# A change to a kernel

A Trainium2 kernel in raw Bass. Each change is traced through the code before it is run; then its result is given, and at the end why.

## The inputs

The reference program's inputs, by name, type and shape:

~~~text
L0_attn_x: float32 [8, 512, 128]
L0_ffn_gate_weight: float32 [64, 128]
L0_ffn_e_bias: float32 [64]
L0_ffn_w1: float32 [64, 64, 128]
L0_ffn_w2: float32 [64, 128, 64]
L0_ffn_w3: float32 [64, 64, 128]
L0_ffn_shared_gate: float32 [128, 128]
L0_ffn_shared_up: float32 [128, 128]
L0_ffn_shared_down: float32 [128, 128]
~~~

## The kernel

This version passes the check below. Parts that the changes do not touch are left out, as marked.

~~~python
from contextlib import ExitStack
import concourse.bass as bass
from concourse import mybir
ALU = mybir.AluOpType
ACT = mybir.ActivationFunctionType
AX = mybir.AxisListType
F32 = mybir.dt.float32
BF16 = mybir.dt.bfloat16
I32 = mybir.dt.int32
U32 = mybir.dt.uint32
P = 128
BATCHES, TOKENS, DIM = 8, 512, 128
HEADS = 16
HD = DIM // HEADS
TILES = TOKENS // P
# ... lines 16 to 20 left out
EXPERTS, TOP, GROUPS, TOP_GROUPS = 64, 8, 8, 4
PER_GROUP = EXPERTS // GROUPS
CAP = 128
SLOTS = EXPERTS * CAP
# ... lines 25 to 28 left out
REC = DIM + EXPERTS + 1
W_COL, TOK_COL = DIM, DIM + EXPERTS
# ... lines 31 to 52 left out
PHASES = {"prologue": ["mean"], "first": PREP_JOBS, "mid": list(SLOT_OF), "last": POST_JOBS, "epilogue": POST_JOBS}
RUNS = {"prologue": 1, "first": 1, "mid": BATCHES - 2, "last": 1, "epilogue": 1}
PREP_STEPS = ["high", "rest", "middle", "low", "r24", "r40", "l0", "l24", "l40",
              "square", "norms", "largest", "slow", "neg_small", "shift"]
POST_STEPS = (["y"] + [f"stats{i}" for i in range(4)] + [f"moments{i}" for i in range(4)]
# ... lines 58 to 61 left out
              + ["mask", "maskb", "wsel", "wsum", "wsum2", "wrec", "recw",
                 "kept", "room", "key"] + [f"slots{i}" for i in range(4)] + ["index"])
# ... lines 64 to 66 left out
def post_norm_block(nc, x, gate_w, e_bias, w1, w2, w3, s_gate, s_up, s_down, out):
    with ExitStack() as ctx:
        def sb(name, shape, dt=F32):
            return ctx.enter_context(nc.sbuf_tensor(name, shape, dt))
        def psum(name, shape, dt=F32):
            return ctx.enter_context(nc.psum_tensor(name, shape, dt))
        def sem(name):
            return ctx.enter_context(nc.semaphore(name))
        records = nc.dram_tensor("records", (SLOTS, REC), F32, kind="Internal").ap()
        sums = [nc.dram_tensor(f"sums{j}", (ACC_ROWS, DIM), F32, kind="Internal").ap() for j in range(SUMS)]
# ... lines 77 to 88 left out
        blank = sb("blank", [P, REC])
# ... lines 90 to 95 left out
        X = sb("X", [P, BATCHES * TILES * DIM])
        V = sb("V", [P, TILES, HEADS, VCOLS])
        centred = sb("centred", [P, 3, TILES * DIM])
        xc, rest, square = (centred[:, k, :] for k in range(3))
        norms = sb("norms", [P, TILES * HEADS])
        largest = sb("largest", [P, 1])
        largest_all = sb("largest_all", [P, 1])
        slow_flag = sb("slow_flag", [P, BATCHES], I32)
        neg_small = sb("neg_small", [P, 1])
        shift = sb("shift", [P, BATCHES])
        shift_now = sb("shift_now", [P, 1])
        AK = sb("AK", [P, TILES, HEADS, HEAD_ROWS], BF16)
        AQ = sb("AQ", [P, TILES, HEADS, HEAD_ROWS], BF16)
        LR = sb("LR", [P, HEADS // 2, 2, TOKENS], BF16)
        E = large[:, EXPERTS * P:].rearrange("p (u i k t) -> p u i k t", u=2, i=QUAD, k=2)
        OT = sb("OT", [P, TOKENS])
        rden = sb("rden", [P, TILES, QUAD])
        O = sb("O", [P, TILES, DIM])
        row_max = sb("row_max", [P, HEADS, TILES])
        row_rest = sb("row_rest", [P, HEADS, TILES])
        stats = sb("stats", [P, TILES, 6])
        moments = sb("moments", [P, TILES, 2])
        log_v = sb("log_v", [P, TILES])
        rstd0 = sb("rstd0", [P, TILES])
        veps = sb("veps", [P, TILES])
        r2 = sb("r2", [P, TILES])
        rstd = sb("rstd", [P, TILES])
        x1 = sb("x1", [P, TILES, DIM])
        x1T = sb("x1T", [P, TOKENS])
        eg = sb("eg", [P, TOKENS])
        sg = sb("sg", [P, TOKENS])
        hT = sb("hT", [P, TOKENS])
        el = sb("el", [P, TILES * EXPERTS])
        scores = sb("scores", [P, TILES * EXPERTS])
        sfc = sb("sfc", [P, TILES * EXPERTS])
        hi4 = sb("hi4", [P, 32, 4])
        lo4 = sb("lo4", [P, 32, 4])
        hi2 = sb("hi2", [P, 32, 2])
        t2 = sb("t2", [P, 32, 2])
        u2 = sb("u2", [P, 32, 2])
        lo2 = sb("lo2", [P, 32, 2])
        hi1 = sb("hi1", [P, 32])
        t1 = sb("t1", [P, 32])
        u1 = sb("u1", [P, 32])
        lo1 = sb("lo1", [P, 32])
        gs = sb("gs", [P, TILES, GROUPS])
        ge = sb("ge", [P, TILES, GROUPS, GROUPS])
        gt = sb("gt", [P, TILES, GROUPS, GROUPS])
        rank = sb("rank", [P, TILES * GROUPS])
        keep = sb("keep", [P, TILES * GROUPS])
        tmp = sb("tmp", [P, TILES * EXPERTS])
        top = sb("top", [P, TILES, 8])
        left = sb("left", [P, TILES * EXPERTS])
        mask = sb("mask", [P, TILES * EXPERTS])
        mask_b = sb("mask_b", [P, TILES, EXPERTS], BF16)
        wsel = sb("wsel", [P, TILES * EXPERTS])
        wsum = sb("wsum", [P, TILES])
        count = sb("count", [P, EXPERTS])
        pos = sb("pos", [P, TILES * EXPERTS])
# ... lines 155 to 164 stand in the diff
        slots_flat = X[:, 0:4 * GROUP_OF * REC]
        slots_in = X[:, 0:4 * GROUP_OF * REC].rearrange("p (s r) -> p s r", s=4)
        eh = X[:, 4 * GROUP_OF * REC:4 * GROUP_OF * REC + 2 * GROUP_OF * FF].rearrange(
            "p (s i f) -> p s i f", s=2, i=GROUP_OF)
        xeT = free_f32[:, 0:2 * GROUP_OF * CAP].rearrange("p (s c) -> p s c", s=2)
        h = free_f32[:, 8 * CAP:8 * CAP + 8 * FF].rearrange("p (s f) -> p s f", s=2)
        ehT = free_f32[:, 8 * CAP + 8 * FF:12 * CAP + 8 * FF].rearrange("p (s c) -> p s c", s=2)
        ye = centred[:, 0:2, :].rearrange("p s (i d) -> p s i d", i=GROUP_OF)
        weight = sb("weight", [P, 4, GROUP_OF])
        number = sb("number", [P, 4, GROUP_OF])
        target = sb("target", [P, 2, GROUP_OF], U32)
        last_stats = sb("last_stats", [P, 2, TILES, 6])
        last_moments = sb("last_moments", [P, 2, TILES, 2])
        last_log = sb("last_log", [P, 2, TILES])
        last_rstd0 = sb("last_rstd0", [P, 2, TILES])
        last_rstd = sb("last_rstd", [P, 2, TILES])
        last_offset = sb("last_offset", [P, 2, TILES])
        minus_mean = sb("minus_mean", [P, TILES])
        last_veps = sb("last_veps", [P, TILES])
        last_r2 = sb("last_r2", [P, TILES])
        def y(q, i):
            return large[:, bass.ds(q * SUMS * TILES * DIM + i * DIM, DIM)]
        def part(q, j):
            return large[:, bass.ds((q * SUMS + j) * TILES * DIM, TILES * DIM)]
        normed = AQ[:, :, :, :].rearrange("p a b c -> p (a b c)").bitcast(F32).rearrange("p (s t) -> p s t", s=4)
        S = psum("S", [P, 4, 512])
        PV = [psum(f"PV{o}", [P, 512]) for o in range(2)]
        M = [psum(f"M{o}", [P, 512]) for o in range(2)]
        Mb = [m[:, :].bitcast(BF16) for m in M]
        setup = sem("setup")
        constants = sem("constants")
        x_loaded = sem("x_loaded")
        small_loaded = sem("small_loaded")
        small_turned = sem("small_turned")
        small_ready = sem("small_ready")
        weights_loaded = sem("weights_loaded")
        records_blank = sem("records_blank")
        dram_blank = sem("dram_blank")
        written = [sem(f"written{o}") for o in range(2)]
        read = [sem(f"read{o}") for o in range(2)]
        prep = sem("prep")
        all_reduced = sem("all_reduced")
        scored = sem("scored")
        exp_done = sem("exp_done")
        unit_weighed = sem("unit_weighed")
        quad_copied = sem("quad_copied")
        quad_turned = sem("quad_turned")
        banks_clear = sem("banks_clear")
        first_turned = sem("first_turned")
        first_taken = [sem(f"first_taken{o}") for o in range(2)]
        pv_recip = sem("pv_recip")
        pv_read = sem("pv_read")
        v_built = sem("v_built")
        shift_taken = sem("shift_taken")
        row_scored = sem("row_scored")
        row_read = sem("row_read")
        row_parts = sem("row_parts")
# ... lines 222 to 228 stand in the diff
        x_turned = sem("x_turned")
        x_copied = sem("x_copied")
        up_done = sem("up_done")
        exp_up = sem("exp_up")
        silu = sem("silu")
        sigmoid = sem("sigmoid")
        h_turned = sem("h_turned")
        h_copied = sem("h_copied")
        down_done = sem("down_done")
        weighted = sem("weighted")
        taken = sem("taken")
        added = [sem(f"added{j}") for j in range(SUMS)]
        parts_loaded = [sem(f"parts_loaded{j}") for j in range(2)]
        halved = sem("halved")
        summed = sem("summed")
        last_scaled = sem("last_scaled")
        normed_done = sem("normed_done")
        act_fin = sem("act_fin")
        stored = [sem(f"stored{j}") for j in range(2)]
        carrier = sem("carrier")
        block = ctx.enter_context(nc.Block())
        def wait(eng, s, value):
            if isinstance(value, int):
                if value > 0:
                    eng.wait_ge(s, value)
            else:
                eng.wait_ge(s, value)
                eng.sem_inc(carrier, 1)
        class Steps:
            def __init__(self, eng, s, names, base):
                self.eng, self.s, self.names, self.base, self.order = eng, s, names, base, 0
            def step(self, name, ins):
                assert self.names[self.order] == name, (self.names[self.order], name)
                self.order += 1
                ins.then_inc(self.s, 1)
            def after(self, name):
                wait_next(self.eng, self.s, self.base + self.names.index(name) + 1)
            def after_alone(self, name):
                wait(self.eng, self.s, self.base + self.names.index(name) + 1)
        def wait_next(eng, s, value):
            if not isinstance(value, int) or value > 0:
                eng.wait_ge(s, value)
        def jobs_before(phase, b, bank):
            n = 0
            for name, jobs in PHASES.items():
                here = sum(BANK[j] == bank for j in jobs)
                if name == phase:
                    return n + (here * (b - 1) if name == "mid" else 0)
                n += here * RUNS[name]
        def job(phase, b, name):
            bank = BANK[name]
            here = [j for j in PHASES[phase] if BANK[j] == bank]
            return bank, jobs_before(phase, b, bank) + here.index(name)
        epilogue_end = [jobs_before("epilogue", 0, o) + sum(BANK[j] == o for j in POST_JOBS) for o in range(2)]
        def prep_at(q, step):
            return q * len(PREP_STEPS) + PREP_STEPS.index(step) + 1
        def post_at(p, step):
            return p * len(POST_STEPS) + POST_STEPS.index(step) + 1
        def act_post_at(p, step):
            return p * len(ACT_POST_STEPS) + ACT_POST_STEPS.index(step) + 1
        def sum_at(q, step):
            return q * len(SUM_STEPS) + SUM_STEPS.index(step) + 1
        def scale_at(q, step):
            return q * len(SCALE_STEPS) + SCALE_STEPS.index(step) + 1
        def tokens_of(t, q, i=0, n=TILES):
            return t[:, bass.ds(q * TILES * DIM + i * DIM, n * DIM)]
        def loads_of(s, u):
            return 4 * (s - u % 4) + 16
# ... lines 297 to 306 stand in the diff
        @block.sync
        def _(sp):
            for q in range(BATCHES):
                if q > 0:
                    sp.wait_ge(x_loaded, 16 * q)
                sp.dma_start(tokens_of(X, q).rearrange("p (i d) -> p i d", i=TILES),
                             x[q].rearrange("(i p) d -> p i d", p=P)).then_inc(x_loaded, 16)
                if q == 0:
                    sp.dma_start(small_w[0:EXPERTS, 0, :], gate_w).then_inc(small_loaded, 16)
                    sp.dma_start(small_w[:, 1, :], s_gate).then_inc(small_loaded, 16)
                    sp.dma_start(small_w[:, 2, :], s_up).then_inc(small_loaded, 16)
                    sp.dma_start(small_w[:, 3, :], s_down).then_inc(small_loaded, 16)
                    sp.dma_start(bias[:, :], e_bias.rearrange("(a e) -> a e", a=1).to_broadcast([P, EXPERTS])
                                 ).then_inc(small_loaded, 16)
            sp.wait_ge(setup, SETUP)
            sp.wait_ge(small_ready, 3)
            sp.dma_start(records.rearrange("(e c) r -> c e r", c=CAP),
                         blank[:, :].unsqueeze(1).to_broadcast([P, EXPERTS, REC])).then_inc(records_blank, 16)
            for j in range(SUMS):
                sp.dma_start(sums[j].rearrange("(p r) d -> p r d", p=P),
                             blank[:, 0:DIM].unsqueeze(1).to_broadcast([P, ACC_ROWS // P, DIM])
                             ).then_inc(dram_blank, 16)
            sp.dma_start(w13[0:FF, :, :], w1.rearrange("e f h -> f e h")).then_inc(weights_loaded, 16)
            sp.dma_start(w13[FF:P, :, :], w3.rearrange("e f h -> f e h")).then_inc(weights_loaded, 16)
            sp.dma_start(w2n[:, :, :], w2.rearrange("e h f -> h e f")).then_inc(weights_loaded, 16)
            sp.wait_ge(scattered, 16 * BATCHES * TILES * TOP)
            def load_slots(s, u):
                if not isinstance(s, int) or s >= 4:
                    wait(sp, x_turned, s - 3)
                    wait(sp, taken, s - 3)
                sp.dma_start(slots_in[:, u, :].rearrange("p (i r) -> p i r", i=GROUP_OF),
                             records[bass.ds(s * GROUP_OF * CAP, GROUP_OF * CAP), :].rearrange("(i c) r -> c i r", c=CAP)
                             ).then_inc(slots_loaded[u], 16)
            for s in range(4):
                load_slots(s, s)
            with sp.Fori(1, STEPS // 4) as r:
                for u in range(4):
                    load_slots(4 * r + u, u)
            for j in range(SUMS):
                sp.wait_ge(added[j], 16 * STEPS)
            def load_parts(q, even, u):
                if not isinstance(q, int) or q >= 2:
                    wait(sp, parts_loaded[u], 8 * SUMS * even)
                for j in range(SUMS):
                    sp.dma_start(part(q, j).rearrange("p (i d) -> p i d", i=TILES),
                                 sums[j][bass.ds(q * TOKENS, TOKENS), :].rearrange("(i p) d -> p i d", p=P)
                                 ).then_inc(parts_loaded[u], 16)
            def store(q, u):
                wait(sp, normed_done, q + 1)
                sp.dma_start(out[bass.ds(q, 1)].rearrange("a (i p) d -> p (a i) d", p=P),
                             normed[:, u, :].rearrange("p (i d) -> p i d", i=TILES)).then_inc(stored[u], 16)
            for u in range(2):
                load_parts(u, 0, u)
            with sp.Fori(1, BATCHES // 2) as r:
                for u in range(2):
                    load_parts(2 * r + u, 2 * r, u)
            with sp.Fori(0, BATCHES // 2) as r:
                for u in range(2):
                    store(2 * r + u, u)
            for u in range(2):
                sp.wait_ge(stored[u], 16 * BATCHES // 2)
        @block.gpsimd
        def _(pool):
            def fill(t, value):
                nc.gpsimd.memset(t, value).then_inc(setup, 1)
            fill(mean_w[:, :], 1.0 / TOKENS)
            fill(ident[:, :], 0.0)
            fill(ident_b[:, :], 0.0)
            fill(ones_b[:, :], 1.0)
            fill(before_b[:, :], 1.0)
            fill(lower[:, :, :], 1.0)
            fill(AQ[:, :, :, ROWS:HEAD_ROWS], 0.0)
            fill(AK[:, :, :, ROWS:ROWS + PARTS], 1.0)
            fill(AK[:, :, :, ROWS + PARTS:HEAD_ROWS], 0.0)
            fill(V[:, :, :, HD:VCOLS], 1.0)
            fill(count[:, :], 0.0)
            fill(eps[:, :], NORM_EPS)
            fill(blank[:, 0:TOK_COL], 0.0)
            nc.gpsimd.iota(slot_base_i[:, :], [[-CAP, EXPERTS]], base=SLOTS, channel_multiplier=0).then_inc(setup, 1)
            nc.gpsimd.iota(token_i[:, :], [[P, TILES]], base=0, channel_multiplier=1).then_inc(setup, 1)
            nc.gpsimd.iota(blank_i[:, :], [[0, 1]], base=ALL_TOKENS, channel_multiplier=1).then_inc(setup, 1)
            pool.wait_ge(setup, SETUP)
            for t in (ident, ident_b):
                nc.gpsimd.affine_select(out=t[:, :], in_=t[:, :], compare_op=ALU.not_equal, fill=1.0, base=0,
                                        pattern=[[-1, P]], channel_multiplier=1).then_inc(constants, 1)
            nc.gpsimd.affine_select(out=before_b[:, :], in_=before_b[:, :], compare_op=ALU.is_gt, fill=0.0, base=0,
                                    pattern=[[1, P]], channel_multiplier=-1).then_inc(constants, 1)
            nc.gpsimd.affine_select(out=lower[:, :, :], in_=lower[:, :, :], compare_op=ALU.is_gt, fill=0.0, base=0,
                                    pattern=[[1, GROUPS], [-1, GROUPS]], channel_multiplier=0).then_inc(constants, 1)
            def reduce_all(q):
                wait(pool, prep, prep_at(q, "largest"))
                nc.gpsimd.partition_all_reduce(largest_all[:, :], largest[:, :], P, bass.bass_isa.ReduceOp.max
                                               ).then_inc(all_reduced, 1)
# ... lines 400 to 405 stand in the diff
                wait(pool, record, 3 * p + 3)
                nc.gpsimd.tensor_scalar(token[:, :], token[:, :], float(TOKENS), None, ALU.add).then_inc(record, 1)
                wait(pool, record, 3 * p + 4)
                wait(pool, post, post_at(p, "index"))
                for i in range(TILES):
                    for k in range(TOP):
# ... lines 412 to 431 stand in the diff
            pool.wait_ge(dram_blank, 16 * SUMS)
            def add_rows(s, u):
                wait(pool, weighted, s + 1)
                for j in range(SUMS):
                    if not isinstance(s, int) or s >= 1:
                        wait(pool, added[j], 16 * s)
                    pool.indirect_dma_start(
                        sums[j], bass.IndirectOffsetOnAxis(ap=target[:, u, j:j + 1], axis=0),
                        ye[:, u, j, :], None, bounds_check=ACC_ROWS - 1, oob_is_err=True,
                        compute_op=ALU.add).then_inc(added[j], 16)
            for s in range(2):
                add_rows(s, s)
            with pool.Fori(1, STEPS // 2) as r:
                for u in range(2):
                    add_rows(2 * r + u, u)
            def scales(q, u):
                g = nc.gpsimd
                t = Steps(pool, last_scaled, SCALE_STEPS, q * len(SCALE_STEPS))
                wait(pool, summed, sum_at(q, "moments3"))
                if not isinstance(q, int) or q >= 1:
                    wait(pool, last_scaled, scale_at(q - 1, "offset"))
                if not isinstance(q, int) or q >= 2:
                    wait(pool, normed_done, q - 1)
                t.step("minus_mean", g.tensor_scalar(minus_mean[:, :], last_moments[:, u, :, 0], -1.0, None, ALU.mult))
                t.step("veps", g.tensor_scalar(last_veps[:, :], last_moments[:, u, :, 1], NORM_EPS, None, ALU.add))
                wait(pool, act_fin, 2 * q + 2)
                t.step("r2", g.tensor_tensor(last_r2[:, :], last_rstd0[:, u, :], last_rstd0[:, u, :], ALU.mult))
                t.after("r2")
                t.step("vr2", g.tensor_tensor(last_r2[:, :], last_r2[:, :], last_veps[:, :], ALU.mult))
                t.after_alone("vr2")
                t.step("corr", g.tensor_scalar(last_r2[:, :], last_r2[:, :], -0.5, 1.5, ALU.mult, ALU.add))
                t.after("corr")
                t.step("rstd", g.tensor_tensor(last_rstd[:, u, :], last_r2[:, :], last_rstd0[:, u, :], ALU.mult))
                t.after("rstd")
                t.step("offset", g.tensor_tensor(last_offset[:, u, :], minus_mean[:, :], last_rstd[:, u, :], ALU.mult))
            for u in range(2):
                scales(u, u)
            with pool.Fori(1, BATCHES // 2) as r:
                for u in range(2):
                    scales(2 * r + u, u)
        @block.tensor
        def _(pe):
            def begin(phase, b, name):
                bank, n = job(phase, b, name)
                wait_next(pe, read[bank], n)
                return bank
            def mean(phase, b, q):
                wait_next(pe, x_loaded, 16 * (q + 1))
                m = begin(phase, b, "mean")
                for i in range(TILES):
                    mm = pe.matmul(M[m][:, 0:DIM], mean_w[:, :], tokens_of(X, q, i, 1), start=i == 0, stop=i == TILES - 1)
                mm.then_inc(written[m], 1)
            def turn_into(bank, j):
                for side, A in enumerate((AK, AQ)):
# ... lines 486 to 494 left out
            def xt(phase, b, p):
                wait_next(pe, post, post_at(p, "x1_3"))
                m = begin(phase, b, "xt")
                for i in range(TILES):
                    mm = pe.transpose(M[m][:, i * P:(i + 1) * P], x1[:, i, :], ident[:, :])
# ... lines 500 to 516 left out
            def down(phase, b, p):
# ... lines 518 to 520 left out
                for i in range(TILES):
                    mm = pe.matmul(M[m][:, i * DIM:(i + 1) * DIM], hT[:, i * P:(i + 1) * P], small_T[:, 3, :],
# ... lines 523 to 574 left out
            def row_maxima(phase, b):
# ... lines 576 to 598 left out
                with pe.Else():
                    pe.sem_inc(row_scored, 24)
# ... lines 601 to 659 left out
            def turn_x(s, u):
# ... lines 661 to 663 left out
                for i in range(GROUP_OF):
                    mm = pe.transpose(S[:, u % 2, i * CAP:(i + 1) * CAP], slots_in[:, u % 4, i * REC:i * REC + DIM],
# ... lines 666 to 682 left out
            def down_step(s, u):
                wait_next(pe, h_copied, s + 1)
                for r in range(2):
                    mm = pe.matmul(M[u % 2][:, 2 * r * DIM:(2 * r + 2) * DIM], ehT[:, u % 2, r * CAP:(r + 1) * CAP],
                                   w2bd_flat[:, bass.ds((2 * s + r) * 2 * DIM, 2 * DIM)], start=True, stop=True)
# ... lines 688 to 708 left out
            with pe.Fori(2, STEPS // 4) as r:
# ... lines 710 to 714 left out
        def _(act):
# ... lines 716 to 720 left out
            def copy_x1T(phase, b):
                bank, n = job(phase, b, "xt")
                wait_next(act, written[bank], n + 1)
                nc.scalar.copy(x1T[:, :], M[bank][:, :]).then_inc(read[bank], 1)
# ... lines 725 to 738 left out
            def build_v(b, lo, hi):
                nc.scalar.copy(V[:, :, lo:hi, 0:HD], tokens_of(X, b).rearrange("p (i h d) -> p i h d", i=TILES, h=HEADS)
                               [:, :, lo:hi, :]).then_inc(v_built, 1)
            def take_turned(phase, b, j):
                bank, n = job(phase, b, f"lr{j}")
                wait(act, written[bank], n + 1)
                nc.scalar.copy(LR[:, j, :, :].rearrange("p a t -> p (a t)"), Mb[bank]).then_inc(read[bank], 1)
            def copy_quad(b, g):
                wait_next(act, unit_weighed, UNITS * b + 2 * g + 2)
                if not isinstance(b, int) or b > 0 or g > 0:
                    wait_next(act, quad_turned, QUADS * b + g)
                nc.scalar.copy(OT[:, :], PV[g % 2][:, :]).then_inc(quad_copied, 1)
            def batch(phase, b):
                wait(act, exp_done, b * CHUNKS)
                wait(act, prep, prep_at(b, "shift"))
                nc.scalar.copy(shift_now[:, :], shift[:, bass.ds(b, 1)]).then_inc(shift_taken, 1)
                wait(act, shift_taken, b + 1)
                for slot in range(SLOTS_PER_BATCH):
                    u = slot // 2
                    for i in range(2 * (slot % 2), 2 * (slot % 2) + 2):
                        n = QUAD * u + i
                        if i == 0 and (u >= 2 or not isinstance(b, int) or b > 0):
                            wait(act, unit_weighed, b * UNITS + u - 1)
                        wait_next(act, scored, b * CHUNKS + n + 1)
                        nc.scalar.activation(E[:, u % 2, 2 * (i // 2):2 * (i // 2) + 2, i % 2, :],
                                             S[:, 2 * (n % 2):2 * (n % 2) + 2, :], ACT.Exp,
                                             bias=shift_now[:, :]).then_inc(exp_done, 1)
                        if i % 2 == 0:
                            for g in range(QUADS - 1):
                                if slot == COPY_SLOT[g]:
                                    copy_quad(b, g)
                            if slot == COPY_SLOT[QUADS - 1] and phase != "first":
                                copy_quad(b - 1, QUADS - 1)
                    if slot == 0:
                        wait(act, x_loaded, 16 * (b + 1))
                        if not isinstance(b, int) or b > 0:
                            wait(act, unit_weighed, b * UNITS - 1)
                        build_v(b, 0, HEADS - QUAD)
                    if slot == 2:
                        wait(act, unit_weighed, b * UNITS)
                        build_v(b, HEADS - QUAD, HEADS)
                    if phase != "last":
                        for j, at in ACT_TAKES.items():
                            if slot == at:
                                take_turned(phase, b, j)
                    if phase != "first":
                        if slot == EXP_SLOT:
                            exp_logits(phase, b, b - 1)
                            exp_gate(phase, b, b - 1)
                        if slot == X1T_SLOT:
                            copy_x1T(phase, b)
                        if slot == NORM_SLOT:
                            norm_start(b - 1)
                        if slot == SIGMOID_SLOT:
                            gate_sigmoid(b - 1)
            nc.scalar.preload_act_table_set("natural_log_exp_and_others")
            act.wait_ge(setup, SETUP)
            act.wait_ge(banks_clear, 2)
            for j in range(1, HEADS // 2, 2):
                act.wait_ge(first_turned, j + 1)
                nc.scalar.copy(LR[:, j, :, :].rearrange("p a t -> p (a t)"), S[:, j % 4, :].bitcast(BF16)
                               ).then_inc(first_taken[1], 1)
            iterations(act, batch)
            copy_quad(BATCHES - 1, QUADS - 1)
# ... lines 803 to 809 stand in the diff
            for n in range(1, WEIGHT_JOBS, 2):
                act.wait_ge(written[1], epilogue_end[1] + n // 2 + 1)
                if n < EXPERTS // 4:
                    nc.scalar.copy(w13[:, 4 * n:4 * n + 4, :], M[1][:, :].rearrange("p (a c) -> p a c", a=4)
                                   ).then_inc(read[1], 1)
                else:
                    r = 4 * (n - EXPERTS // 4)
                    act.wait_ge(w2_cleared, 1)
                    src = M[1][:, :].rearrange("p (a c) -> p a c", a=4)
                    nc.scalar.copy(w2bd[0:FF, r:r + 4, 0:DIM], src[0:FF, :, :])
                    nc.scalar.copy(w2bd[FF:P, r:r + 4, DIM:2 * DIM], src[FF:P, :, :]).then_inc(read[1], 1)
            def copy_x(s, u):
                wait_next(act, x_turned, s + 1)
                if not isinstance(s, int) or s >= 2:
                    wait_next(act, up_done, s - 1)
                nc.scalar.copy(xeT[:, u % 2, :], S[:, u % 2, :]).then_inc(x_copied, 1)
            def exp_step(s, u):
                wait_next(act, up_done, s + 1)
                if not isinstance(s, int) or s >= 2:
                    wait_next(act, silu, 3 * s - 3)
                e = eh[:, u % 2, :, :]
                nc.scalar.activation(e, S[:, 2 + u % 2, :].rearrange("p (i c) -> p i c", i=GROUP_OF)[:, :, 0:FF],
                                     ACT.Exp, scale=-1.0).then_inc(exp_up, 1)
            def sigmoid_step(s, u):
                e = eh[:, u % 2, :, :]
                wait_next(act, silu, 3 * s + 1)
                nc.scalar.activation(e, e, ACT.Ln).then_inc(sigmoid, 1)
                wait_next(act, sigmoid, 2 * s + 1)
                nc.scalar.activation(e, e, ACT.Exp, scale=-1.0).then_inc(sigmoid, 1)
            def step(s, u):
                whole = not isinstance(s, int)
                if whole or s < STEPS:
                    copy_x(s, u)
                if whole or 0 <= s - 1 < STEPS:
                    exp_step(s - 1, u - 1)
                    sigmoid_step(s - 1, u - 1)
            step(0, 0)
            step(1, 1)
            with act.Fori(1, STEPS // 2) as r:
                for u in range(2):
                    step(2 * r + u, u + 2)
            step(STEPS, STEPS)
            def last_rsqrt(q, u):
                wait_next(act, summed, sum_at(q, "moments3"))
                nc.scalar.activation(last_log[:, u, :], last_moments[:, u, :, 1], ACT.Ln, bias=eps[:, :]
                                     ).then_inc(act_fin, 1)
                wait_next(act, act_fin, 2 * q + 1)
                nc.scalar.activation(last_rstd0[:, u, :], last_log[:, u, :], ACT.Exp, scale=-0.5).then_inc(act_fin, 1)
            def last_out(q, even, u):
                wait(act, last_scaled, scale_at(q, "offset"))
                if not isinstance(even, int) or even > 0:
                    wait(act, stored[u], 8 * even)
                for i in range(TILES):
                    last = nc.scalar.activation(normed[:, u, i * DIM:(i + 1) * DIM], y(q, i),
# ... lines 864 to 869 left out
            with act.Fori(1, BATCHES // 2) as r:
# ... lines 871 to 874 left out
        def _(dve):
# ... lines 876 to 902 left out
            def row_maxima(b):
# ... lines 904 to 924 left out
                with dve.Else():
                    dve.sem_inc(row_read, 24)
                    dve.sem_inc(row_parts, 6)
            def operand(A, lo, hi):
                return A[:, :, :, lo:hi].rearrange("p i h c -> p (i h) c")
            def prep_parts(phase, b, q, step, after):
# ... lines 931 to 933 left out
                v.tensor_tensor(xc[:, :].rearrange("p (i d) -> p i d", i=TILES),
                                tokens_of(X, q).rearrange("p (i d) -> p i d", i=TILES),
                                M[bank][:, 0:DIM].unsqueeze(1).to_broadcast([P, TILES, DIM]),
# ... lines 937 to 981 left out
            def post_x1(p, t):
# ... lines 983 to 985 left out
                wait(dve, record, 3 * p + 1)
                for i in range(TILES):
                    t.step(f"x1_{i}", v.tensor_scalar(x1[:, i, :], O[:, i, :], moments[:, i, 0:1], rstd[:, i:i + 1],
# ... lines 989 to 1019 left out
                t.after("u2")
                t.step("lo2", v.tensor_tensor(lo2[:, :, :], t2[:, :, :], u2[:, :, :], ALU.max))
                t.step("hi1", v.tensor_tensor(hi1[:, :], hi2[:, :, 0], hi2[:, :, 1], ALU.max))
                t.step("t1", v.tensor_tensor(t1[:, :], hi2[:, :, 0], hi2[:, :, 1], ALU.min))
                t.after("lo2")
                t.step("u1", v.tensor_tensor(u1[:, :], lo2[:, :, 0], lo2[:, :, 1], ALU.max))
                t.after("u1")
                t.step("lo1", v.tensor_tensor(lo1[:, :], t1[:, :], u1[:, :], ALU.max))
                t.after("lo1")
                t.step("gs", v.tensor_tensor(gs[:, :, :].rearrange("p i g -> p (i g)"), hi1[:, :], lo1[:, :], ALU.add))
                t.after("gs")
                full = [P, TILES, GROUPS, GROUPS]
                other = gs[:, :, :].unsqueeze(2).to_broadcast(full)
                own = gs[:, :, :].unsqueeze(3).to_broadcast(full)
                t.step("ge", v.tensor_tensor(ge[:, :, :, :], other, own, ALU.is_ge))
                t.step("gt", v.tensor_tensor(gt[:, :, :, :], other, own, ALU.is_gt))
                t.after("ge")
                t.step("geL", v.tensor_tensor(ge[:, :, :, :], ge[:, :, :, :], lower[:, :, :].unsqueeze(1).to_broadcast(full),
                                              ALU.mult))
                t.after("geL")
                t.step("beats", v.tensor_tensor(gt[:, :, :, :], ge[:, :, :, :], gt[:, :, :, :], ALU.max))
                t.after("beats")
                t.step("rank", v.tensor_reduce(rank[:, :], gt[:, :, :, :].rearrange("p i a c -> p (i a) c"), AX.X, ALU.add))
                t.after("rank")
                t.step("keep", v.tensor_scalar(keep[:, :], rank[:, :], float(TOP_GROUPS), None, ALU.is_lt))
                t.after("keep")
                t.step("tmp", v.tensor_tensor(tmp[:, :].rearrange("p (g e) -> p g e", e=PER_GROUP), s8,
                                              keep[:, :].unsqueeze(2).to_broadcast([P, TILES * GROUPS, PER_GROUP]), ALU.mult))
            def post_top(p, t):
                ie = lambda a: a[:, :].rearrange("p (i e) -> p i e", i=TILES)
                t.after("tmp")
                t.step("tmp0", v.tensor_scalar(tmp[:, :], tmp[:, :], 0.0, None, ALU.add))
                t.after_alone("tmp0")
                for i in range(TILES):
                    t.step(f"top{i}", v.max(top[:, i, :], ie(tmp)[:, i, :]))
                t.after_alone("top3")
                for i in range(TILES):
                    t.step(f"rest{i}", v.match_replace(ie(left)[:, i, :], top[:, i, :], ie(tmp)[:, i, :], BELOW_ALL))
                t.after("rest3")
                t.step("mask", v.tensor_tensor(mask[:, :], left[:, :], tmp[:, :], ALU.not_equal))
                t.after("mask")
                t.step("maskb", v.tensor_copy(mask_b[:, :, :].rearrange("p i e -> p (i e)"), mask[:, :]))
            def post_shared_out(phase, b, p):
                bank, n = job(phase, b, "down")
                wait_next(dve, written[bank], n + 1)
                v.tensor_tensor(tokens_of(Z, p), M[bank][:, :], x1[:, :, :].rearrange("p i d -> p (i d)"), ALU.add
                                ).then_inc(read[bank], 1)
            def post_record(p, t):
                ie = lambda a: a[:, :].rearrange("p (i e) -> p i e", i=TILES)
                t.step("wsel", v.tensor_tensor(wsel[:, :], mask[:, :], scores[:, :], ALU.mult))
                t.after("wsel")
                t.step("wsum", v.tensor_reduce(wsum[:, :], ie(wsel), AX.X, ALU.add))
                t.after("wsum")
                t.step("wsum2", v.tensor_scalar(wsum[:, :], wsum[:, :], 1e-20, 1.0 / SCALE, ALU.add, ALU.mult))
                t.after("wsum2")
# ... lines 1075 to 1082 stand in the diff
                bank, n = job(phase, b, "pos")
                ie = lambda a: a[:, :].rearrange("p (i e) -> p i e", i=TILES)
                wait_next(dve, written[bank], n + 1)
                v.tensor_tensor(ie(pos), M[bank][:, 0:TILES * EXPERTS].rearrange("p (i e) -> p i e", i=TILES),
                                count[:, :].unsqueeze(1).to_broadcast([P, TILES, EXPERTS]), ALU.add).then_inc(read[bank], 1)
                wait_next(dve, read[bank], n + 1)
                t.step("kept", v.scalar_tensor_tensor(kept[:, :], pos[:, :], float(CAP), mask[:, :], ALU.is_lt, ALU.mult))
                t.step("room", v.tensor_tensor(ie(key), slot_base[:, :].unsqueeze(1).to_broadcast([P, TILES, EXPERTS]),
                                               ie(pos), ALU.subtract))
                t.after("room")
                t.step("key", v.tensor_tensor(key[:, :], key[:, :], kept[:, :], ALU.mult))
                t.after_alone("key")
                for i in range(TILES):
                    t.step(f"slots{i}", v.max(best[:, i, :], ie(key)[:, i, :]))
                t.after("slots3")
                _, index = record_of(p)
                t.step("index", v.tensor_scalar(index[:, :], best[:, :, :].rearrange("p i k -> p (i k)"), -1.0,
                                                float(SLOTS), ALU.mult, ALU.add))
            def post_totals(phase, b, p):
                bank, n = job(phase, b, "totals")
                wait_next(dve, written[bank], n + 1)
                v.tensor_tensor(count[:, :], M[bank][:, 0:EXPERTS], count[:, :], ALU.add).then_inc(read[bank], 1)
            def batch(phase, b):
                p, q = b - 1, b + 1
                t = Steps(dve, post, POST_STEPS, p * len(POST_STEPS))
                w = Steps(dve, prep, PREP_STEPS, q * len(PREP_STEPS))
                with_post, with_prep = phase != "first", phase != "last"
                row_maxima(b)
                if with_prep:
                    prep_parts(phase, b, q, w.step, w.after)
                    prep_rows(w.step, w.after)
                if with_post:
                    leave(p, QUADS - 1)
                    wait(dve, pv_read, QUADS * b)
                    post_norm(p, t)
                if with_prep:
                    take_turned(phase, b, 0)
                if with_post:
                    post_x1(p, t)
                if with_prep:
                    prep_norms(w.step, w.after)
                    take_turned(phase, b, 1)
                if with_post:
                    post_shared(phase, b, p, t)
                    post_scores(phase, b, p, t)
                    post_shared_h(phase, b, p, t)
                leave(b, 0)
                if with_post:
                    post_groups(p, t)
                if with_prep:
                    take_turned(phase, b, 2)
                if with_post:
                    post_top(p, t)
                    post_shared_out(phase, b, p)
                    post_record(p, t)
# ... lines 1138 to 1168 left out
            v.tensor_copy(blank[:, TOK_COL:REC], blank_i[:, :]).then_inc(small_ready, 1)
# ... lines 1170 to 1192 left out
            for n in range(0, WEIGHT_JOBS, 2):
# ... lines 1194 to 1197 left out
                else:
                    r = 4 * (n - EXPERTS // 4)
                    v.tensor_copy(w2bd[0:FF, r:r + 4, 0:DIM], src[0:FF, :, :])
                    v.tensor_copy(w2bd[FF:P, r:r + 4, DIM:2 * DIM], src[FF:P, :, :]).then_inc(read[0], 1)
# ... lines 1202 to 1220 left out
            def take_weights(s, u):
# ... lines 1222 to 1224 left out
                v.tensor_copy(weight[:, u % 4, :], slots_flat[:, bass.ds((u % 4) * GROUP_OF * REC + W_COL + GROUP_OF * s,
                                                                        GROUP_OF, step=REC + 1)])
                v.tensor_copy(number[:, u % 4, :], slots_in[:, u % 4, TOK_COL::REC]).then_inc(taken, 1)
            def weigh_step(s, u):
# ... lines 1229 to 1234 left out
                for i in range(GROUP_OF):
                    last = v.tensor_scalar(ye[:, u % 2, i, :], M[u % 2][:, i * DIM:(i + 1) * DIM],
# ... lines 1237 to 1252 left out
            with dve.Fori(2, STEPS // 4) as r:
# ... lines 1254 to 1283 left out
            with dve.Fori(1, BATCHES // 2) as r:
# ... lines 1285 to 1289 left out
def kernel(**inputs):
# ... lines 1291 to 1299 left out
    args.append(nc.dram_tensor("out_dram", (BATCHES, TOKENS, DIM), F32, kind="ExternalOutput").ap())
    post_norm_block(nc, *args)
    return run_bass_kernel_spmd(nc, [arrays], core_ids=[0]).results[0]["out_dram"]
~~~

## The check

Each version is built for the chip and then run in the instruction-level simulator with its race detector on. The run must end, and the outputs must be finite and agree with the reference within bounds. A version can fail by a data race, a semaphore race, a deadlock, NaN or inf, wrong values, a read of memory that it has not written, or a refusal by the build. The simulator fills memory that was never written with NaN and refuses most reads of bytes that still belong to an earlier tile. The race detector takes semaphore waits and drains, with what follows from them, as order. Queue order serves between TensorE's matmuls and transposes, except in the row-tile case below; on another engine it does not order a compute instruction's write after an earlier compute instruction's read, whatever the distance. It also counts as data races, when nothing orders them, two engines on one PSUM bank and 32-partition quadrant, reads included; two matmuls from different row tiles of one tiling mode into one bank and quadrant; and two Pool instructions in which different Q7 cores both read or both write the same 16 partitions, the cores being counted from each operand's start partition. A wait on an engine's compute instruction covers its earlier compute instructions. Most reads of SBUF or PSUM bytes last written under another tensor's name are refused, padding included.

## Change 1, to the kernel above

~~~diff
--- before.py
+++ after.py
@@ -155,10 +155,8 @@
         kept = sb("kept", [P, TILES * EXPERTS])
         key = sb("key", [P, TILES * EXPERTS])
         best = sb("best", [P, TILES, 8])
-        index = sb("index", [P, TILES * 8], U32)
-        rec = sb("rec", [P, TILES, REC])
-        last_rec = centred[:, 0:2, :].rearrange("p k t -> p (k t)")[:, 0:TILES * REC].rearrange("p (i r) -> p i r", i=TILES)
-        last_index = sb("last_index", [P, TILES * 8], U32)
+        recs = [sb(f"rec{k}", [P, TILES, REC]) for k in range(2)]
+        indices = [sb(f"index{k}", [P, TILES * 8], U32) for k in range(2)]
         Z = sb("Z", [P, BATCHES * TILES * DIM])
         w2bd = large[:, EXPERTS * P:].rearrange("p (r c) -> p r c", c=2 * DIM)
         free_f32 = AK[:, :, :, :].rearrange("p a b c -> p (a b c)").bitcast(F32)
@@ -222,7 +220,6 @@
         post = sem("post")
         act_post = sem("act_post")
         scattered = sem("scattered")
-        record_free = sem("record_free")
         record = sem("record")
         w2_cleared = sem("w2_cleared")
         slots_loaded = [sem(f"slots_loaded{j}") for j in range(4)]
@@ -297,10 +294,12 @@
         def last_of_all(p):
             return isinstance(p, int) and p == BATCHES - 1
         def record_of(p):
-            return (last_rec, last_index) if last_of_all(p) else (rec, index)
+            return recs[p % 2], indices[p % 2]
+        def scatters_before(p):
+            return 16 * TILES * TOP * max(p - 1, 0)
         def iterations(eng, body):
             body("first", 0)
-            with eng.Fori(1, BATCHES - 1) as b:
+            for b in range(1, BATCHES - 1):
                 body("mid", b)
             body("last", BATCHES - 1)
         SETUP = 16
@@ -400,6 +399,7 @@
             def scatter(p):
                 rec, index = record_of(p)
                 wait(pool, post, post_at(p, "x1_3"))
+                wait(pool, scattered, scatters_before(p))
                 if not last_of_all(p):
                     nc.gpsimd.tensor_copy(rec[:, :, 0:DIM], x1[:, :, :]).then_inc(record, 1)
                 nc.gpsimd.tensor_copy(rec[:, :, TOK_COL], token[:, :]).then_inc(record, 1)
@@ -412,20 +412,14 @@
                         pool.indirect_dma_start(
                             records, bass.IndirectOffsetOnAxis(ap=index[:, i * TOP + k:i * TOP + k + 1], axis=0),
                             rec[:, i, :], None, bounds_check=SLOTS - 1, oob_is_err=False).then_inc(scattered, 16)
-            def free_record(p):
-                wait(pool, scattered, 16 * TILES * TOP * (p + 1))
-                pool.sem_inc(record_free, 1)
             def batch(phase, b):
                 if phase != "last":
                     reduce_all(b + 1)
                 if phase != "first":
                     scatter(b - 1)
-                if phase == "mid":
-                    free_record(b - 1)
             reduce_all(0)
             pool.wait_ge(records_blank, 16)
             pool.wait_ge(small_ready, 3)
-            pool.sem_inc(record_free, 1)
             pool.sem_inc(record, 1)
             iterations(pool, batch)
             scatter(BATCHES - 1)
@@ -803,7 +797,8 @@
             norm_start(BATCHES - 1)
             copy_x1T("epilogue", BATCHES)
             act.wait_ge(post, post_at(BATCHES - 1, "x1_3"))
-            nc.scalar.copy(last_rec[:, :, 0:DIM], x1[:, :, :]).then_inc(record, 1)
+            act.wait_ge(scattered, scatters_before(BATCHES - 1))
+            nc.scalar.copy(record_of(BATCHES - 1)[0][:, :, 0:DIM], x1[:, :, :]).then_inc(record, 1)
             exp_gate("epilogue", BATCHES, BATCHES - 1)
             exp_logits("epilogue", BATCHES, BATCHES - 1)
             gate_sigmoid(BATCHES - 1)
@@ -1075,8 +1070,7 @@
                 t.step("wrec", v.reciprocal(wsum[:, :], wsum[:, :]))
                 t.after("wrec")
                 rec, _ = record_of(p)
-                if not last_of_all(p):
-                    wait_next(dve, record_free, p + 1)
+                wait_next(dve, scattered, scatters_before(p))
                 t.step("recw", v.tensor_tensor(rec[:, :, W_COL:W_COL + EXPERTS], ie(scores),
                                                wsum[:, :].unsqueeze(2).to_broadcast([P, TILES, EXPERTS]), ALU.mult))
             def post_pos(phase, b, p, t):
~~~

### Trace

1. The diff, hunk by hunk.
 - Buffers: `rec`, `index`, `last_rec` (a view of `centred`) and `last_index` become `recs[0..1]` ([P, 4, 193] F32) and `indices[0..1]` ([P, 32] U32).
 - The semaphore `record_free` is removed.
 - `record_of(p)` picks by `p % 2`. `scatters_before(p)` = 16*4*8*max(p-1, 0) = 512*max(p-1, 0). `iterations` becomes a Python range for b = 1..6.
 - Pool `scatter` gains a wait on `scattered` after the `x1_3` wait.
 - Pool loses `free_record`, its call in the mid phase and the first `sem_inc(record_free, 1)`.
 - The Activation epilogue waits `scattered` >= `scatters_before(7)` = 3072 and copies `x1` into `recs[1]`.
 - Vector `post_record` waits on `scattered` in place of `record_free`.

2. Space. A record buffer is 4*193*4 = 3088 bytes per partition. Before there was one such buffer plus two index tiles of 128 bytes; now there are two plus two index tiles. The growth is 3088 bytes. The sizes of `large`, `w13` and others are left out, so the total cannot be formed. Growth this small gives no ground for a refusal.

3. Unrolling. `b` is now an int in the mid phase. `p % 2` and `max(p - 1, 0)` need an int, and p = b-1 is 0..5 in the mid phase, 6 in "last" and 7 in the epilogue.
 `jobs_before("mid", b, bank)` gives `n + here * (b - 1)`, the same numbers as before. `wait` takes its int branch, with no `carrier` increment, and skips a value of 0. `wait_next` also skips 0.
 In the Activation batch, `not isinstance(b, int) or b > 0` stays true for b = 1..6. The body of the matrix engine's `row_maxima` is partly left out; its visible Else adds 24 to `row_scored` per batch whether b is an int or not. Nothing printed breaks.

4. Who writes each record byte before the scatter? Columns 0:128 come from Pool's `tensor_copy` (Activation's copy for p = 7), columns 128:192 from `recw`, and column 192 from the `token` copy. Each lands under `recs[p % 2]`'s own name, and `index` is written in full by the "index" step. No unwritten column reaches a DMA. GpSimd writes SBUF only here, and the Activation copy is SBUF to SBUF, so the operands are legal.

5. The `record` count. It starts at 1 and each p adds 3: the x1 copy, the token-column copy and the token add. Before the add of p, `record` is 1 + 3p + 2 = 3p + 3, which `wait(pool, record, 3 * p + 3)` asks. For p = 7 the x1 copy is Activation's, and 24 needs both copies. Vector's `wait(dve, record, 3 * p + 1)` before x1 still covers the previous x1 copy. This closes.

6. Is the threshold aimed at the right scatter? The buffer of p was last read by scatter(p-2). Scatters 0..p-2 total 512*(p-1), which is `scatters_before(p)`.
 - p = 0, 1: value 0, fresh buffers, no wait needed.
 - p = 2: 512, for scatter(0) on `recs[0]`.
 - p = 5: 2048, for scatters 0..3.
 - p = 7: 3072, for scatters 0..5.
 As a plain total the number is right. What remains is which increments can form it.

7. Which increments may be in flight at the wait? Pool in order:
 - b = 1: scatter(0) issues 32 indirect DMAs, each `then_inc(scattered, 16)`. The old code then ran `wait(pool, scattered, 16 * TILES * TOP * (p + 1))` = 512 with exactly 512 issued. That wait is gone.
 - b = 2: scatter(1) waits for `scatters_before(1)` = 0, that is nothing on `scattered`. After `x1_3`, `record` and `index` it issues 32 more DMAs. Up to 1024 is now outstanding on the one semaphore.
 - b = 3: scatter(2) waits for `scattered` >= 512.
 Can scatter(1)'s increments help reach 512 while a DMA of scatter(0) is still reading `recs[0]` or `indices[0]`? The Trainium skill's DMA page says the semaphore increment of a DMA issued from GpSimd is made of one write from each of the 16 engines, which finish independently. It warns that with two DMAs in flight on one semaphore, a wait for the earlier one's total can pass on completions of the later one. Same-queue issue does not order completion.

8. Does another wait prove scatter(0) complete before scatter(1) issues? Pool's waits between them are `prep` (largest), `post` (x1_3, index) and `record`; none depends on the completion of a scatter's DMA. Vector's `wait_next(dve, scattered, scatters_before(p))` is 0 for p = 0 and p = 1, so "index" of p = 1 carries no such order. `records_blank` precedes both scatters. The first full-total wait left is `sp.wait_ge(scattered, 16 * BATCHES * TILES * TOP)` = 4096, after everything. Nothing closes the suspicion.

9. The same in a middle trip. Scatter(4) is issued after a wait for 1536, nominally scatters 0..2. Scatter(3) may be in flight then, so at p = 5 the wait for 2048 can be met by a mix of scatter(3) and scatter(4) increments. At p = 7, Activation waits 3072 while scatter(6), which takes the total issued to 3584, can be in flight beside scatter(5). Every nonzero use has this form, on Pool, Vector and Activation.
 Vector's wait for p = 2 is the same: nothing holds scatter(1), already issuable once its `index` step is done, back until that wait has passed.

10. How the surrounding code treats partial counts. `sp.wait_ge(x_loaded, 16 * q)` stands before each next x load, `add_rows` waits `added[j]` at 16*s before the next increment of it, and `load_slots` uses four semaphores. Each keeps a wait's count from being met by a later DMA. The new `scattered` waits have no such guard.

11. The data consequence. If 512 is met by the mix, Pool's `tensor_copy(rec[:, :, 0:DIM], x1)` for p = 2 can overwrite `recs[0]` under a DMA of scatter(0) still reading it. That is the data side of the same fault. The wait itself is where the ambiguity sits, before the copy it guards.

12. Deadlock? All awaited totals are issued earlier by Pool: scatter(p) needs 512*(p-1), and 512*p is already issued. Vector's wait sits before "index" of p, which only scatter(p) needs. There is no cycle. Removing `record_free` drops both its increments and its only wait, so nothing dangles. The freed `centred` alias only removes a constraint.

13. Weighing. Space, counts, aliasing and progress close. The fault is that `scattered` is one semaphore with two batches of DMAs in flight, and the waits for 512*(p-1) from p = 2 on can be met by different increments. It holds by structure, first at scatter(2) or at Vector's `recw` for p = 2. A data race on `recs[0]` follows from the same cause and ranks second, since the wait precedes the overwriting copy. The forecast is a semaphore race.

Verdict before the run: it fails with a semaphore race (chance of passing: 6 in 100).

### Result

The version failed with a semaphore race.

~~~text
SemaphoreRace: Pool (I-566) waits for semaphore $133 scattered >= 512, which can be met by Pool (I-363) (incremented it to 16), Pool (I-366) (incremented it to 32), Pool (I-369) (incremented it to 48), Pool (I-372) (incremented it to 64), Pool (I-375) (incremented it to 80), Pool (I-378) (incremented it to 96), Pool (I-381) (incremented it to 112), Pool (I-384) (incremented it to 128), Pool (I-387) (incremented it to 144), Pool (I-390) (incremented it to 160), Pool (I-393) (incremented it to 176), Pool (I-396) (incremented it to 192), Pool (I-399) (incremented it to 208), Pool (I-402) (incremented it to 224), Pool (I-405) (incremented it to 240), Pool (I-408) (incremented it to 256), Pool (I-411) (incremented it to 272), Pool (I-414) (incremented it to 288), Pool (I-417) (incremented it to 304), Pool (I-420) (incremented it to 320), Pool (I-423) (incremented it to 336), Pool (I-426) (inc
~~~

## Trying a fix

Step 7 found it. Pool (I-566) is scatter(2)'s wait for `scattered` >= 512 on $133. The listed increments from I-363 on begin with scatter(0)'s DMAs; the list is cut after I-426, before any that can be assigned to scatter(1).

~~~diff
--- before.py
+++ after.py
@@ -220,5 +220,5 @@
         post = sem("post")
         act_post = sem("act_post")
-        scattered = sem("scattered")
+        scattered = [sem(f"scattered{k}") for k in range(2)]
         record = sem("record")
         w2_cleared = sem("w2_cleared")
@@ -297,5 +297,5 @@
             return recs[p % 2], indices[p % 2]
         def scatters_before(p):
-            return 16 * TILES * TOP * max(p - 1, 0)
+            return 16 * TILES * TOP * (p // 2)
         def iterations(eng, body):
             body("first", 0)
@@ -329,5 +329,6 @@
             sp.dma_start(w13[FF:P, :, :], w3.rearrange("e f h -> f e h")).then_inc(weights_loaded, 16)
             sp.dma_start(w2n[:, :, :], w2.rearrange("e h f -> h e f")).then_inc(weights_loaded, 16)
-            sp.wait_ge(scattered, 16 * BATCHES * TILES * TOP)
+            for k in range(2):
+                sp.wait_ge(scattered[k], 16 * (BATCHES // 2) * TILES * TOP)
             def load_slots(s, u):
                 if not isinstance(s, int) or s >= 4:
@@ -400,5 +401,5 @@
                 rec, index = record_of(p)
                 wait(pool, post, post_at(p, "x1_3"))
-                wait(pool, scattered, scatters_before(p))
+                wait(pool, scattered[p % 2], scatters_before(p))
                 if not last_of_all(p):
                     nc.gpsimd.tensor_copy(rec[:, :, 0:DIM], x1[:, :, :]).then_inc(record, 1)
@@ -412,5 +413,5 @@
                         pool.indirect_dma_start(
                             records, bass.IndirectOffsetOnAxis(ap=index[:, i * TOP + k:i * TOP + k + 1], axis=0),
-                            rec[:, i, :], None, bounds_check=SLOTS - 1, oob_is_err=False).then_inc(scattered, 16)
+                            rec[:, i, :], None, bounds_check=SLOTS - 1, oob_is_err=False).then_inc(scattered[p % 2], 16)
             def batch(phase, b):
                 if phase != "last":
@@ -798,5 +799,5 @@
             copy_x1T("epilogue", BATCHES)
             act.wait_ge(post, post_at(BATCHES - 1, "x1_3"))
-            act.wait_ge(scattered, scatters_before(BATCHES - 1))
+            act.wait_ge(scattered[(BATCHES - 1) % 2], scatters_before(BATCHES - 1))
             nc.scalar.copy(record_of(BATCHES - 1)[0][:, :, 0:DIM], x1[:, :, :]).then_inc(record, 1)
             exp_gate("epilogue", BATCHES, BATCHES - 1)
@@ -1071,5 +1072,5 @@
                 t.after("wrec")
                 rec, _ = record_of(p)
-                wait_next(dve, scattered, scatters_before(p))
+                wait_next(dve, scattered[p % 2], scatters_before(p))
                 t.step("recw", v.tensor_tensor(rec[:, :, W_COL:W_COL + EXPERTS], ie(scores),
                                                wsum[:, :].unsqueeze(2).to_broadcast([P, TILES, EXPERTS]), ALU.mult))
~~~

Each parity has its own semaphore. Pool waits for 512*(p//2), everything issued on it, before scatter(p) adds more, so Pool, Vector and Activation waits are unambiguous; scatter(p-1) may stay in flight. The final totals are 2048 each. The semaphore count equals the original's, since `record_free` is gone. The risk is a left-out use of `scattered`, or a second fault exposed by dropping the wait in `free_record` or by unrolling. Chance of passing: 86 in 100.

The patched version passed the check.

The pass confirms that the patched version builds, ends and shows no further race or wrong value; it was not run on a chip. The patch cures the fault. It gives up no part of the change: scatter(p-1) may still be in flight when scatter(p) issues, and the waits cover only DMAs on the same buffer. No hunk was tested alone. The printed lines show no other place to mend.

## Why change 1 failed

The message names the wait and the semaphore; the printed part of its list ends before scatter(1)'s increments, so their part is read from the code. The deciding rule is that an increment that a wait does not count, but that can help to meet it, must be ordered after the wait or after the increments it counts. Scatter(1)'s are ordered after neither. The Trainium skill's DMA page gives the hardware ground. Before the change, `free_record` made Pool wait for the full total after each of scatters 0 to 5, before the next scatter.

A chip would be exposed too (not run): the page reports such a shared count passing before the earlier DMA has landed.

The trace in hindsight. The forecast was right. Steps 7 and 8 decided it, and both hold. The run settles step 13's open choice between Pool at scatter(2) and Vector at `recw`: a Pool wait for 512 is reported. The overwrite of `recs[0]` in step 11 was not reported by itself, and the patched version orders the copy after the reads. Step 2 leaves the space total open and step 3 leaves part of `row_maxima` open; the patched version, with the same buffers and the same unrolled loop, settles both for the build and, on the paths that its run took, for the simulator.

To carry over. When a change double-buffers DMA sources and drops the wait that drained each batch, look at each wait for a partial total for increments that it does not count. Each must be ordered after the wait or after the increments that it counts. If one is not, a cure is a semaphore per buffer, with the totals recounted and each buffer's full total awaited before its next batch is issued.
